# A change to a kernel

A Trainium2 kernel in raw Bass. Each change is traced through the code before it is run; then its result is given, and at the end why.

## The inputs

The reference program's inputs, by name, type and shape:

~~~text
x: float32 [128, 32, 128]
ctx_1024: float32 [128, 257, 128]
mask_BxS2_bk0: bool [128, 257]
mask_Bx1x1xS2_if1: int32 [128, 1, 1, 257]
L0_xattn_g1: float32 [128]
L0_xattn_b1: float32 [128]
L0_xattn_g2: float32 [128]
L0_xattn_b2: float32 [128]
L0_xattn_Wq: float32 [128, 1024]
L0_xattn_Wkv: float32 [128, 2048]
L0_xattn_Wout: float32 [1024, 128]
L0_attn_W_in: float32 [128, 128]
L0_attn_b_in: float32 [128]
L0_attn_W_gate: float32 [128, 128]
L0_attn_b_gate: float32 [128]
L0_attn_forget_lambda: float32 [128]
L0_ffn_w_gate: float32 [384, 128]
L0_ffn_w_up: float32 [384, 128]
L0_ffn_w_down: float32 [128, 384]
L1_xattn_W_q: float32 [128, 128]
L1_xattn_b_q: float32 [128]
L1_xattn_W_k: float32 [128, 128]
L1_xattn_b_k: float32 [128]
L1_xattn_W_v: float32 [128, 128]
L1_xattn_b_v: float32 [128]
L1_xattn_W_o: float32 [128, 128]
L1_xattn_b_o: float32 [128]
L1_attn_W_qkv: float32 [128, 384]
L1_attn_b_qkv: float32 [384]
L1_attn_W_proj: float32 [128, 128]
L1_attn_b_proj: float32 [128]
L1_ffn_gate_w: float32 [16, 128]
L1_ffn_w_gate_up: float32 [16, 128, 128]
L1_ffn_w_down: float32 [16, 64, 128]
L1_ffn_shared_w_gate: float32 [352, 128]
L1_ffn_shared_w_up: float32 [352, 128]
L1_ffn_shared_w_down: float32 [128, 352]
L1_ffn_shared_gate_w: float32 [1, 128]
~~~

## The kernel

This version passes the check below. Parts that the changes do not touch are left out, as marked.

~~~python
from contextlib import ExitStack
import numpy as np
import concourse.bass as bass
from concourse import mybir
F32 = mybir.dt.float32
BF16 = mybir.dt.bfloat16
F32R = mybir.dt.float32r
U8 = mybir.dt.uint8
I32 = mybir.dt.int32
ALU = mybir.AluOpType
ACT = mybir.ActivationFunctionType
AX = mybir.AxisListType
ds = bass.ds
P = 128
B, L, D = 128, 32, 128
N_CTX = 257
TOK = B * L
TILES = TOK // P
BPT = P // L
CH = 512
CHUNKS = TOK // CH
H = 16
DH0 = 64
DH1 = D // H
# ... lines 25 to 31 stand in the diff
NEG1 = 1e9
RNE = 12582912.0
QMAX = 32767.0
FF0 = 384
FB0 = FF0 // P
WBLK = 32
E_N, E_FF = 16, 64
PAIRS = E_N // 2
SH_FF = 352
SH_BLOCKS = [(0, 128), (128, 128), (256, 96)]
HI, LO = 0, 1
PASSES = ((LO, HI), (HI, LO), (HI, HI))
even = lambda n: n + n % 2
# ... lines 45 to 48 left out
def ln_stats(k, stack, name, extra=None):
    nc = k.nc
    n = TILES + (extra is not None)
    tile = lambda part: stack.enter_context(nc.sbuf_tensor(f"{name}_{part}", [P, n], F32))
    stats = k.stats[:, 0:n]
    mean, rstd, twice = tile("mean"), tile("rstd"), tile("twice")
    mean_sum, mean_diff, var, var_eps, inv, error, inner = (tile(part) for part in (
        "mean_sum", "mean_diff", "var", "var_eps", "inv", "error", "inner"))
    chain, inv_ready, root_ready = k.sem(f"{name}_chain"), k.sem(f"{name}_inv_ready"), k.sem(f"{name}_root_ready")
    with nc.Block() as block:
        @block.vector
        def _(dve):
# ... lines 61 to 63 left out
            first = int(extra is not None)
# ... lines 65 to 67 left out
            dve.wait_ge(chain, first + 3)
            nc.vector.tensor_scalar(mean[:], mean_sum[:], 0.5, None, ALU.mult).then_inc(chain, 1)
            nc.vector.scalar_tensor_tensor(mean_diff[:], mean_diff[:], 0.25, mean_diff[:], ALU.mult, ALU.mult).then_inc(chain, 1)
            dve.wait_ge(chain, first + 5)
            nc.vector.scalar_tensor_tensor(var[:], var[:], 1.0 / D, mean_diff[:], ALU.mult, ALU.add).then_inc(chain, 1)
            dve.wait_ge(chain, first + 6)
            def rsqrt(root, n, before):
                nc.vector.tensor_scalar(var_eps[:], var[:], EPS, None, ALU.add).then_inc(chain, 1)
                dve.wait_ge(chain, before + 1)
                nc.vector.reciprocal(inv[:], var_eps[:]).then_inc(inv_ready, 1)
# ... lines 78 to 85 left out
            if extra is not None:
                nc.vector.tensor_tensor(inner[:], rstd[:], rstd[:], ALU.mult).then_inc(chain, 1)
                dve.wait_ge(chain, first + 11)
                nc.vector.tensor_tensor(var[:], var[:], inner[:], ALU.mult).then_inc(chain, 1)
                dve.wait_ge(chain, first + 12)
                rsqrt(twice, 2, first + 12)
                nc.vector.tensor_tensor(twice[:], twice[:], rstd[:], ALU.mult).then_inc(chain, 1)
                dve.wait_ge(chain, first + 17)
# ... lines 94 to 99 left out
def layer_norm_T(k, name, yT):
    nc = k.nc
    with ExitStack() as stack:
# ... lines 103 to 105 left out
        z_ready, turned, copied = k.sem(f"{name}_z_ready"), k.sem(f"{name}_turned"), k.sem(f"{name}_copied")
        with nc.Block() as block:
            @block.vector
            def _(dve):
                with dve.Fori(0, CHUNKS // 4) as g:
                    for i in range(4):
# ... lines 112 to 117 left out
                        last.then_inc(z_ready, 1)
# ... lines 119 to 138 left out
def setup(k, io):
    nc = k.nc
    keep = k.keep
    sb = lambda name, shape, dt=F32: keep.enter_context(nc.sbuf_tensor(name, shape, dt))
    k.x = sb("x", [P, TILES * D])
    k.stats = sb("stats", [P, TILES + 1, 6])
    k.ident = sb("ident", [P, P])
# ... lines 146 to 166 left out
    ROWS = 12
# ... lines 168 to 171 left out
    k.A, k.U = (k.xattn0_weights.enter_context(nc.sbuf_tensor(n, [P, H, P], F32)) for n in ("A", "U"))
    with ExitStack() as stack:
        tb = lambda name, shape, dt=F32: stack.enter_context(nc.sbuf_tensor(name, shape, dt))
        rows = tb("rows", [ROWS, D])
# ... lines 176 to 190 left out
        turned, copied = k.sem("weights_turned"), k.sem("weights_copied")
        stats_ready = k.sem("x_stats_ready")
        rows_ready, mask_ready, mask_stored = k.sem("shared_gate_row"), k.sem("mask_ready"), k.sem("mask_stored")
        first = [(wkv0[:], io["L0_xattn_Wkv"]), (wq0[:], io["L0_xattn_Wq"]),
# ... lines 195 to 229 left out
        half = lambda t, h: t[DH0 * (h % 2):DH0 * (h % 2 + 1), h // 2, :]
        products = []
        for h in (0, 1, 8, 9):
            heads = range(h, h + 8, 2)
# ... lines 234 to 256 left out
        with nc.Block() as block:
# ... lines 258 to 285 left out
            def _(dve):
# ... lines 287 to 296 left out
                blocks = lambda a: a.rearrange("p j (n e) -> p (j n) e", e=WBLK)
# ... lines 298 to 347 left out
def wait(eng, sem, count):
    if not isinstance(count, int) or count > 0:
        eng.wait_ge(sem, count)
def wait_apart(k, eng, sem, count):
    eng.wait_ge(sem, count)
    eng.sem_inc(k.passed, 1)
# ... lines 354 to 361 left out
def live(g, j, ahead, n=B):
    return not isinstance(g, int) or 0 <= 8 * g + j + ahead < n
def xattn0_inputs(k, io, stack):
# ... lines 365 to 367 left out
    with ExitStack() as st:
        z2 = st.enter_context(nc.sbuf_tensor("lat_z2", [P, 2, 4, D], F32))
        lat = st.enter_context(nc.sbuf_tensor("lat_affine", [P, 2, 4, D], F32))
        tail = st.enter_context(nc.sbuf_tensor("ctx_tail_affine", [P, 2, D], F32))
        bank = [st.enter_context(nc.psum_tensor(f"lat_ps{u}", [P, CH], F32)) for u in range(2)]
        tail_ps = st.enter_context(nc.psum_tensor("lat_ps_tail", [P, P], F32))
        z2_ready, turned, copied = k.sem("lat_z2_ready"), k.sem("lat_turned"), k.sem("lat_copied")
        scaled, affine_ready, stored = k.sem("lat_scaled"), k.sem("lat_affine_ready"), [k.sem(f"lat_stored{u}") for u in range(2)]
        tail_z, tail_scaled, tail_turned, tail_stored = (k.sem(f"ctx_tail_{n}") for n in ("z", "scaled", "turned", "stored"))
# ... lines 377 to 379 left out
        with nc.Block() as block:
            @block.vector
            def _(dve):
                nc.vector.tensor_scalar(tail[:, 0, :], k.ctx_tail[:], mean[:, TILES:TILES + 1], rstd[:, TILES:TILES + 1],
                                        ALU.subtract, ALU.mult).then_inc(tail_z, 1)
                with dve.Fori(0, CHUNKS // 2) as g:
                    c = g * 2
                    for u in range(2):
# ... lines 388 to 395 left out
                        nc.vector.tensor_tensor(lat[:, u], z2[:, u], spread(k.g2), ALU.mult).then_inc(scaled, 1)
# ... lines 397 to 400 left out
            def _(pool):
                pool.wait_ge(tail_z, 1)
                nc.gpsimd.tensor_tensor(tail[:, 0, :], tail[:, 0, :], k.g1[:], ALU.mult).then_inc(tail_scaled, 1)
                pool.wait_ge(tail_scaled, 1)
                nc.gpsimd.tensor_tensor(tail[:, 1, :], tail[:, 0, :], k.b1[:], ALU.add).then_inc(tail_scaled, 1)
                with pool.Fori(0, CHUNKS // 2) as g:
                    c = g * 2
                    for u in range(2):
                        pool.wait_ge(scaled, c + (u + 1))
                        nc.gpsimd.tensor_tensor(lat[:, u], lat[:, u], spread(k.b2), ALU.add).then_inc(affine_ready, 1)
            @block.tensor
            def _(pe):
# ... lines 413 to 422 left out
                nc.tensor.transpose(tail_ps[:], tail[:, 1, :], k.ident[:]).then_inc(tail_turned, 1)
            @block.scalar
            def _(act):
                act.sem_inc(copied, 2)
                with act.Fori(0, CHUNKS // 2) as g:
                    c = g * 2
                    for u in range(2):
                        act.wait_ge(turned, c + (u + 3))
                        nc.scalar.activation(k.latT[:, ds((c + u) * CH, CH)], bank[u][:], ACT.Identity, bias=k.b2c,
                                             scale=k.g2c).then_inc(copied, 1)
                act.wait_ge(copied, CHUNKS + 2)
            @block.sync
            def _(sp):
                for u in range(2):
                    sp.sem_inc(stored[u], 16)
                with sp.Fori(0, CHUNKS // 2) as g:
                    c = g * 2
                    for u in range(2):
                        sp.wait_ge(affine_ready, c + (u + 1))
                        sp.dma_start(k.lat_dram[ds((c + u) * CH, CH), :].rearrange("(t p) d -> p t d", p=P),
                                     lat[:, u]).then_inc(stored[u], 16)
                sp.wait_ge(tail_scaled, 2)
                sp.dma_start(k.ctx_tail_dram, tail[:, 1, :]).then_inc(tail_stored, 16)
def xattn0(k, io):
    nc = k.nc
    with ExitStack() as stack:
        xattn0_inputs(k, io, stack)
        sb = lambda name, shape, dt=F32: stack.enter_context(nc.sbuf_tensor(name, shape, dt))
        psum = lambda name: stack.enter_context(nc.psum_tensor(name, [P, CH], F32))
        sem = k.sem
        raw = sb("a_raw", [P, 8, 2, D])
        stats, mv = sb("a_stats", [P, 2, 2, 6]), sb("a_mv", [P, 2, 2, 2])
        var, rstd = sb("a_var", [P, 2, 2]), sb("a_rstd", [P, 2, 2])
        z = sb("a_z", [P, 2, 2, D])
        xn = sb("a_xn", [P, 8, 2, D])
        tail = sb("a_tail", [P, 8, D])
        xnT = sb("a_xnT", [P, 2, 8, even(KEYS0)], F32R)
        kept = sb("a_kept", [P, 2, BPT, N_CTX], BF16)
        bias = sb("a_bias", [P, 8, KEYS0])
# ... lines 462 to 473 stand in the diff
        raw_loaded = [sem(f"a_raw_loaded{j}") for j in range(8)]
        kept_loaded = [sem(f"a_kept_loaded{u}") for u in range(2)]
        tail_loaded = [sem(f"a_tail_loaded{u}") for u in range(2)]
        stats_ready, mv_ready, var_ready, rstd_ready = sem("a_stats_ready"), sem("a_mv_ready"), sem("a_var_ready"), sem("a_rstd_ready")
        z_ready, scaled, xn_ready = sem("a_z_ready"), sem("a_scaled"), sem("a_xn_ready")
# ... lines 479 to 493 stand in the diff
        with nc.Block() as block:
            @block.sync
            def _(sp):
                def load_raw(g, j):
                    sp.dma_start(raw[:, j % 8], io["ctx_1024"][ds(g * 8 + j, 1), 0:2 * P, :].rearrange(
                        "b (t p) d -> p (b t) d", p=P)).then_inc(raw_loaded[j % 8], 16)
# ... lines 500 to 505 stand in the diff
                        wait(sp, z_ready, s + 1)
                        load_raw(g + 1, j)
# ... lines 508 to 522 stand in the diff
                    sp.wait_ge(stored, count)
                sp.wait_ge(zeroed, 1)
                run_steps(sp, step, LEAD)
# ... lines 526 to 549 stand in the diff
                        wait(pool, masked, s * 4 + 8 - 4)
                        lat = k.latT[:, ds((t + 2) * P, P)].rearrange("p (b l) -> p b l", l=L)
                        last = k.tailT[:, ds((t + 2) * BPT, BPT)].unsqueeze(2)
                        lat_half, last_half = ((lambda half, r=r: xnT[:, half, slots, r]) for r in (slice(2 * P, 2 * P + L), slice(KEYS0 - 1, KEYS0)))
                        nc.gpsimd.tensor_copy(lat_half(HI), lat)
                        nc.gpsimd.tensor_copy(last_half(HI), last).then_inc(keys_hi, 1)
                        wait_apart(k, pool, keys_hi, t + 3)
                        nc.gpsimd.tensor_tensor(lat_half(LO), lat, lat_half(HI), ALU.subtract)
                        nc.gpsimd.tensor_tensor(last_half(LO), last, last_half(HI), ALU.subtract)
                        wait_apart(k, pool, kept_loaded[u], (g + 2) * 16)
                        nc.gpsimd.tensor_scalar(bias[:, slots, 0:2 * P], kept[:, u, :, 0:2 * P], NEG0, -NEG0, ALU.mult, ALU.add)
                        nc.gpsimd.tensor_scalar(bias[:, slots, KEYS0 - 1:KEYS0], kept[:, u, :, 2 * P:N_CTX], NEG0, -NEG0,
                                                ALU.mult, ALU.add).then_inc(keys_ready, 1)
                run_steps(pool, step, LEAD)
# ... lines 564 to 628 stand in the diff
                        wait_apart(k, dve, x_added, t)
                        tile_stats(k, t - 1).then_inc(x_stats_ready, 1)
                dve.wait_ge(zeroed, 1)
                run_steps(dve, step, LEAD, LAG)
                dve.wait_ge(x_stats_ready, TILES)
# ... lines 634 to 676 stand in the diff
                            wait(act, proj_ready, t)
                        nc.scalar.activation(oT[:, :, b * L:(b + 1) * L].rearrange("p (f h) l -> p f h l", f=2),
                                             out_ps[:, :, 0:2 * P].rearrange("p f (h l) -> p f h l", l=L), ACT.Copy).then_inc(oT_ready, 1)
                run_steps(act, step, LEAD, LAG)
# ... lines 681 to 728 stand in the diff
                    t = tile_of(g, j)
                    wait(pe, q_copied, (t + ahead) * 4 + hg)
                    for h in range(4):
                        last = nc.tensor.matmul(q_ps[:, h * P:(h + 1) * P], k.A[:, 4 * hg + h, :],
                                                k.latT[:, ds((t + ahead) * P, P)], start=True, stop=True)
# ... lines 734 to 764 stand in the diff
                            last = nc.tensor.transpose(ctx_ps[:, kt * P:(kt + 1) * P], xn[:, n, kt, :], k.ident[:])
                        last.then_inc(ctx_turned, 1)
                    if here:
                        values(g, j, 1)
                        tail_values(g, j)
                run_steps(pe, step, LEAD, LAG)
    k.xattn0_weights.close()
def rglru0(k, io):
    nc = k.nc
    with ExitStack() as stack:
        sb = lambda name, shape: stack.enter_context(nc.sbuf_tensor(name, shape, F32))
        psum = lambda name: stack.enter_context(nc.psum_tensor(name, [P, CH], F32))
        sem = k.sem
# ... lines 778 to 780 left out
        ln_ps = [psum("r_ln0"), psum("r_ln1")]
        z_ready, ln_turned, ln_copied = sem("r_ln_z_ready"), sem("r_ln_turned"), sem("r_ln_copied")
# ... lines 783 to 786 left out
        in_ps, rec_ps = [psum("r_in0"), psum("r_in1")], [psum("r_rec0"), psum("r_rec1")]
        hT_ps = [psum("r_hT0"), psum("r_hT1")]
        gates_done, gates_read, chain = sem("r_gates_done"), sem("r_gates_read"), sem("r_softplus_chain")
        with nc.Block() as block:
            @block.tensor
            def _(pe):
# ... lines 793 to 798 left out
                for c in range(CHUNKS):
                    pe.wait_ge(z_ready, c + 1)
# ... lines 801 to 808 left out
            def _(act):
                def gates(c):
# ... lines 811 to 813 left out
                    nc.scalar.activation(alpha[:, cols], rec_ps[c % 2][:], ACT.Sigmoid, bias=k.b_gate).then_inc(gates_read, 1)
                act.wait_ge(chain, 1)
                nc.scalar.activation(sp_[:, 1:2], sp_[:, 0:1], ACT.Exp, scale=-1.0).then_inc(chain, 1)
                for c in range(CHUNKS):
                    act.wait_ge(ln_turned, c + 1)
                    nc.scalar.activation(yT[:, c * CH:(c + 1) * CH], ln_ps[c % 2][:], ACT.Copy).then_inc(ln_copied, 1)
# ... lines 820 to 824 left out
                nc.scalar.activation(alpha[:], alpha[:], ACT.Exp, scale=sp_[:, 5:6]).then_inc(gates_read, 1)
                act.wait_ge(gates_read, CHUNKS + 1)
            @block.vector
            def _(dve):
                size, e, q, q2, t, rate = (sp_[:, j:j + 1] for j in range(6))
                nc.vector.scalar_tensor_tensor(size, k.lam, -1.0, k.lam, ALU.mult, ALU.max).then_inc(chain, 1)
                for c in range(CHUNKS):
# ... lines 832 to 836 left out
                    last.then_inc(z_ready, 1)
# ... lines 838 to 840 left out
                nc.vector.reciprocal(q, q).then_inc(chain, 1)
# ... lines 842 to 856 left out
        squared, rooted, beta_ready, drive_ready, cleared, scanned, turned, added = (
            sem(f"r_{n}") for n in ("squared", "rooted", "beta_ready", "drive_ready", "cleared", "scanned", "turned", "added"))
# ... lines 859 to 930 left out
def tensor_scale(k, name, stack, maxima, factor=None):
# ... lines 932 to 934 left out
    chain, turned = k.sem(f"{name}_chain"), k.sem(f"{name}_turned")
    with ExitStack() as st:
        rows = st.enter_context(nc.sbuf_tensor(f"{name}_rows", [P, n, P], F32))
        rows_ps = st.enter_context(nc.psum_tensor(f"{name}_rows_ps", [P, CH], F32))
        with nc.Block() as block:
            @block.vector
            def _(dve):
# ... lines 942 to 947 left out
                scaled = 3
                if factor is not None:
                    nc.vector.tensor_scalar(q[:, 1], q[:, 1], factor, None, ALU.mult).then_inc(chain, 1)
                    scaled = 4
# ... lines 952 to 966 left out
def ffn0(k, io):
    nc = k.nc
    with ExitStack() as stack:
        sb = lambda name, shape: stack.enter_context(nc.sbuf_tensor(name, shape, F32))
        sem = k.sem
# ... lines 972 to 975 left out
        W = 2 * CH
        ITEMS = FB0 * TOK // W
        part = sb("f_part", [P, 3, W])
        gs_max, o_max = sb("f_gs_max", [P, 1, ITEMS]), sb("f_o_max", [P, 1, ITEMS])
        [(step, inv)] = tensor_scale(k, "f_y", stack, yT[:].unsqueeze(1))
        with ExitStack() as st:
# ... lines 982 to 985 left out
            scaled, y_ready, y_hi, y_lo, w_hi, w_lo = (sem(f"f_{n}") for n in ("y_scaled", "y_ready", "y_hi", "y_lo", "w_hi", "w_lo"))
# ... lines 987 to 990 left out
            with nc.Block() as block:
                @block.scalar
                def _(act):
                    def scale(c):
# ... lines 995 to 1163 left out
        down_ps, turn_ps = ([stack.enter_context(nc.psum_tensor(f"f_{n}{u}", [P, CH], F32)) for u in range(2)] for n in ("down", "turn"))
        x_stats_ready, o_scaled, o_quantised, down_done, down_copied, turned, added = (
            sem(f"f_{n}") for n in ("x_stats_ready", "o_scaled", "o_quantised", "down_done", "down_copied", "turned", "added"))
# ... lines 1167 to 1229 left out
def xattn1(k, io):
    nc = k.nc
    sem = k.sem
    with ExitStack() as stack:
        sb = lambda name, shape, dt=F32: stack.enter_context(nc.sbuf_tensor(name, shape, dt))
        q_all = sb("b_q", [P, TOK])
        tailT = sb("b_tailT", [P, B])
        with ExitStack() as st:
# ... lines 1238 to 1241 left out
            z_ready, ln_turned, ln_copied = sem("b_ln_z_ready"), sem("b_ln_turned"), sem("b_ln_copied")
            tail, v_tail = (st.enter_context(nc.sbuf_tensor(n, [B, D], F32)) for n in ("b_tail", "b_v_tail"))
            q_ps = [st.enter_context(nc.psum_tensor(f"b_q_ps{u}", [P, CH], F32)) for u in range(2)]
            tail_ps, v_ps = (st.enter_context(nc.psum_tensor(n, [P, P], F32)) for n in ("b_tail_ps", "b_v_tail_ps"))
# ... lines 1246 to 1304 left out
        bias = sb("b_bias", [P, 8, N_CTX])
# ... lines 1306 to 1309 left out
        neg = sb("b_neg", [P, 2, GROUPS, N_CTX])
        nmax = sb("b_nmax", [P, 2, GROUPS])
        prob = sb("b_prob", [P, 4, GROUPS, N_CTX])
        rsum, rinv = sb("b_rsum", [P, 4, GROUPS]), sb("b_rinv", [P, 4, GROUPS])
        probT = sb("b_probT", [P, 2, CH])
# ... lines 1315 to 1317 left out
        oT_sum, oT = sb("b_oT_sum", [P, P]), sb("b_oT", [P, P])
        psum = lambda name: stack.enter_context(nc.psum_tensor(name, [P, CH], F32))
        score_ps = [psum(f"b_score{g}") for g in range(GROUPS)]
        turn_ps = [psum("b_turn0"), psum("b_turn1")]
        out_ps, in_ps = psum("b_out"), psum("b_in")
        proj_ps = out_ps[:, P:2 * P]
        raw_loaded = [sem(f"b_raw_loaded{j}") for j in range(8)]
        kept_loaded, v_rows_loaded = ([sem(f"b_{n}_loaded{u}") for u in range(2)] for n in ("kept", "v_rows"))
        in_turned, in_copied, keys_ready, q_ready = sem("b_in_turned"), sem("b_in_copied"), sem("b_tile_keys_ready"), sem("b_q_ready")
        k_done, k_ready, v_done, v_ready = (sem(f"b_{n}") for n in ("k_done", "k_ready", "v_done", "v_ready"))
        scored, masked, exped, rinv_ready = (sem(f"b_{n}") for n in ("scored", "masked", "exped", "rinv_ready"))
        turned, probT_ready = [sem(f"b_turned{n}") for n in range(2)], [sem(f"b_probT_ready{n}") for n in range(2)]
        out_ready, weight_ready, last_ready, own_ready, sum_ready, oT_ready, proj_ready, x_added = (
            sem(f"b_{n}") for n in ("out_ready", "weight_ready", "last_ready", "own_ready", "sum_ready", "oT_ready",
                                    "proj_ready", "x_added"))
        x_stats_ready, biased = sem("b_x_stats_ready"), sem("b_biased")
        LEAD, LAG = 5, 2
        def tile_of(g, j, ahead=0):
            return g * 2 + (j + ahead) // 4
# ... lines 1337 to 1456 left out
                def exp(g, j, grp):
                    s, n, par = g * 8 + j, (j + 2) % 4, j % 2
                    act.wait_ge(masked, s * 4 + (9 + grp))
                    nc.scalar.activation(prob[:, n, grp, :], neg[:, par, grp, :], ACT.Exp, bias=nmax[:, par, grp:grp + 1],
                                         scale=-1.0, accum_out=rsum[:, n, grp:grp + 1]).then_inc(exped, 1)
# ... lines 1462 to 1490 left out
                def score(g, j):
                    s, n, tile = g * 8 + j, (j + 2) % 4, (j + 2) // 4 % 2
                    pe.wait_ge(k_ready, s + 3)
                    if n == 0:
                        pe.wait_ge(q_ready, tile_of(g, j, 2) + 1)
                    wait(pe, masked, s * 4 + 8)
                    for grp in range(GROUPS):
                        rows = slice(grp * 32, grp * 32 + 32)
                        last = nc.tensor.matmul(score_ps[grp][:, 0:N_CTX], qbd[rows, tile, n], kT[rows, n, :], start=True, stop=True)
                    last.then_inc(scored, 1)
                def turn(g, j, kt):
                    for grp in range(GROUPS):
                        last = nc.tensor.transpose(turn_ps[kt][:, grp * P:(grp + 1) * P],
                                                   prob[:, j % 4, grp, kt * P:(kt + 1) * P], k.ident[:])
                    last.then_inc(turned[kt], 1)
                def values(g, j, kt):
                    s = g * 8 + j
                    pe.wait_ge(probT_ready[kt], s + 1)
                    for grp in range(GROUPS):
                        rows = slice(grp * 32, grp * 32 + 32)
                        last = nc.tensor.matmul(out_ps[rows, 0:P], v[:, j, kt, rows], probT[:, kt, grp * P:(grp + 1) * P],
                                                start=False, stop=(kt == 1), skip_group_check=True)
                    return last
# ... lines 1514 to 1577 left out
    sem = k.sem
    POOL_HEADS = 12
    with ExitStack() as stack:
        sb = lambda name, shape, dt=F32: stack.enter_context(nc.sbuf_tensor(name, shape, dt))
        psum = lambda name: stack.enter_context(nc.psum_tensor(name, [P, CH], F32))
# ... lines 1583 to 1588 left out
        rmax, rsum, rinv = sb("s_rmax", [P, H]), sb("s_rsum", [P, H]), sb("s_rinv", [P, 2, H])
        probT, out, oT = sb("s_probT", [P, GROUPS, P]), sb("s_out", [P, 2, D]), sb("s_oT", [P, P])
        query_row, mask_row = sb("s_query_row", [L, P], BF16), sb("s_mask_row", [L, H, L], BF16)
        y_ps, qk_ps, v_ps, turn_ps, out_ps, proj_ps = (psum(f"s_{n}_ps") for n in ("y", "qk", "v", "turn", "out", "proj"))
        score_ps = [psum("s_score0"), psum("s_score1")]
        rows_ready, z_ready, y_turned, y_ready, qk_done, q_ready, keys_ready, spread_pool, spread_act, v_done, v_ready, biased = (
            sem(f"s_{n}") for n in ("rows_ready", "z_ready", "y_turned", "y_ready", "qk_done", "q_ready", "keys_ready", "spread_pool",
                                    "spread_act", "v_done", "v_ready", "biased"))
        scored, max_ready, shift_ready, exped, sum_ready, rinv_ready, turned, probT_ready = (
            sem(f"s_{n}") for n in ("scored", "max_ready", "shift_ready", "exped", "sum_ready", "rinv_ready", "turned", "probT_ready"))
        out_done, out_ready, out_turned, oT_ready, proj_done, x_added = (
            sem(f"s_{n}") for n in ("out_done", "out_ready", "out_turned", "oT_ready", "proj_done", "x_added"))
        x_stats_ready = sem("s_x_stats_ready")
        LEAD, LAG = 5, 2
# ... lines 1603 to 1763 left out
        last = nc.tensor.matmul(out, w(a), x(b), start=(start and n == 0), stop=(stop and n == len(PASSES) - 1))
# ... lines 1765 to 1767 left out
    sem = k.sem
    GRP = CH // P
    with ExitStack() as stack:
        sb = lambda name, shape, dt=F32: stack.enter_context(nc.sbuf_tensor(name, shape, dt))
        psum = lambda name: stack.enter_context(nc.psum_tensor(name, [P, CH], F32))
        logitT = sb("mr_logitT", [E_N, 2, CH])
        logits, rest, marked, first, second = (sb(f"mr_{n}", [P, TILES, E_N]) for n in ("logits", "rest", "marked", "first", "second"))
# ... lines 1775 to 1779 left out
        routed, copied, turned, gathered, y_hi, y_lo, loaded, w_hi, w_lo = (
            sem(f"mr_{n}") for n in ("routed", "copied", "turned", "gathered", "y_hi", "y_lo", "loaded", "w_hi", "w_lo"))
# ... lines 1782 to 1790 left out
                def turn(c, u):
                    pe.wait_ge(gathered, c + (u + 1))
                    wait_apart(k, pe, copied, c + (u + 3))
                    for j in range(GRP):
                        last = nc.tensor.transpose(token_ps[u][:, j * E_N:(j + 1) * E_N], logitT[:, u, j * P:(j + 1) * P],
                                                   k.ident[0:E_N, 0:E_N])
                    last.then_inc(turned, 1)
# ... lines 1798 to 1933 left out
    sem = k.sem
# ... lines 1935 to 1937 left out
        sb = lambda name, shape: stack.enter_context(nc.sbuf_tensor(name, shape, F32))
# ... lines 1939 to 1957 left out
        psum = lambda name: stack.enter_context(nc.psum_tensor(name, [P, CH], F32))
        act_in, mul_in = ([psum(f"m_{n}{u}") for u in range(2)] for n in ("g", "h"))
        gated_ps, expert_ps, shared_ps, turn_ps = (psum(f"m_{n}") for n in ("gated", "expert", "shared", "turn"))
# ... lines 1961 to 1968 left out
        experts_copied, shared_taken, total_ready, turned, x_added = (
            sem(f"m_{n}") for n in ("experts_copied", "shared_taken", "total_ready", "turned", "x_added"))
        rows = lambda j: P if j < PAIRS else SH_BLOCKS[j - PAIRS][1]
# ... lines 1972 to 2124 left out
    def sem(name):
        k.in_use.append(nc.alloc_semaphore(name=name))
        return k.in_use[-1]
    k.sem = sem
    k.keep0 = nc.dram_tensor("keep0", [B, N_CTX], BF16, kind="Internal").ap()
    k.keep1 = nc.dram_tensor("keep1", [B, N_CTX], BF16, kind="Internal").ap()
    k.lat_dram = nc.dram_tensor("latents_normalised", [TOK, D], F32, kind="Internal").ap()
    k.ctx_tail_dram = nc.dram_tensor("ctx_tail_normalised", [B, D], F32, kind="Internal").ap()
# ... lines 2133 to 2176 left out
def kernel(**inputs):
# ... lines 2178 to 2183 left out
    for name, a in {**inputs, **constants()}.items():
# ... lines 2185 to 2188 left out
        io[name] = nc.dram_tensor(f"in_{name}", a.shape, _mybir.dt.from_np(a.dtype), kind="ExternalInput").ap()
# ... lines 2190 to 2193 left out
~~~

## The check

Each version is built for the chip and then run in the instruction-level simulator with its race detector on. The run must end, and the outputs must be finite and agree with the reference within bounds. A version can fail by a data race, a semaphore race, a deadlock, NaN or inf, wrong values, a read of memory that it has not written, or a refusal by the build. The simulator fills memory that was never written with NaN and refuses most reads of bytes that still belong to an earlier tile.

## Change 1, to the kernel above

~~~diff
--- before.py
+++ after.py
@@ -25,7 +25,7 @@
 GROUPS = 4
 HG = H // GROUPS
 KEYS0 = N_CTX + L
-TAIL0 = L + 1
+N_BLOCKS = 2 * P // L
 HALF = P // 2
 EPS = 1e-5
 NEG0 = 3e38
@@ -462,12 +462,12 @@
         qT = sb("a_qT", [P, 2, 2, BPT, H, L], F32R)
         neg = sb("a_neg", [P, GROUPS, KEYS0])
         nmax = sb("a_nmax", [P, 2, GROUPS])
-        prob = sb("a_prob", [P, 2, GROUPS, KEYS0])
-        prob_tail = sb("a_prob_tail", [P, 2, 2, 2, HALF])
+        prob = sb("a_prob", [P, 2, GROUPS, (N_BLOCKS + 2) * L])
+        blocks, tail_blocks = sb("a_blocks", [P, 2, 4, 2, GROUPS, L]), sb("a_tail_blocks", [P, 2, 2, GROUPS, L])
+        probT, tail_probT = sb("a_probT", [P, 2, 4, 2, P]), sb("a_tail_probT", [P, 2, 2, P])
         rsum, rinv = sb("a_rsum", [P, 2, GROUPS]), sb("a_rinv", [P, 2, GROUPS])
-        probT = sb("a_probT", [P, 3, CH])
         oT = sb("a_oT", [P, H, P])
-        score_ps, turn_ps = [psum("a_score0"), psum("a_score1")], [psum("a_turn0"), psum("a_turn1")]
+        score_ps = [psum(f"a_score{grp}") for grp in range(GROUPS)]
         out_ps = stack.enter_context(nc.psum_tensor("a_out", [P, 2, CH], F32))
         ctx_ps, q_ps = psum("a_ctx"), psum("a_q")
         proj_ps = ctx_ps[:, 2 * P:2 * P + D]
@@ -479,15 +479,16 @@
         ctx_turned, xnT_hi, xnT_ready, keys_hi, keys_ready = (sem(f"a_{n}") for n in ("ctx_turned", "xnT_hi", "xnT_ready", "tile_keys_hi", "tile_keys_ready"))
         q_ready, q_hi, q_copied = sem("a_q_ready"), sem("a_q_hi"), sem("a_q_copied")
         scored, masked, exped, rinv_ready, prob_ready = (sem(f"a_{n}") for n in ("scored", "masked", "exped", "rinv_ready", "prob_ready"))
-        turned, probT_ready = [sem(f"a_turned{n}") for n in range(3)], [sem(f"a_probT_ready{n}") for n in range(3)]
+        blocks_ready = sem("a_blocks_ready")
+        probT_loaded, tail_probT_loaded = ([sem(f"a_{n}_loaded{u}") for u in range(2)] for n in ("probT", "tail_probT"))
         out_ready, oT_ready, proj_ready, x_added = (sem(f"a_{n}") for n in ("out_ready", "oT_ready", "proj_ready", "x_added"))
-        zeroed, tail_prob_ready = sem("a_zeroed"), sem("a_tail_prob_ready")
+        zeroed = sem("a_zeroed")
         x_stats_ready = sem("a_x_stats_ready")
-        LEAD, LAG = 5, 1
+        LEAD, LAG = 6, 1
         def tile_of(g, j, ahead=0):
             return g * 2 + (j + ahead) // 4
         def quarter(b):
-            return (1, b + 1) if b < 3 else (2, 0)
+            return (1, b + 2) if b < 2 else (2, b - 2)
         def q_half(g, j, half):
             ahead, hg = quarter(j % 4)
             return qT[:, half, (j // 4 + ahead) % 2, :, 4 * hg:4 * hg + 4, :].rearrange("p b h l -> p h b l")
@@ -500,6 +501,18 @@
                 def load_kept(t, u):
                     sp.dma_start(kept[:, u], k.keep0[ds(t * BPT, BPT), :].unsqueeze(0).broadcast_to([P, BPT, N_CTX]))\
                         .then_inc(kept_loaded[u], 16)
+                def spread_prob(g, j):
+                    s, n = g * 8 + j, (j + 1) % 2
+                    sp.wait_ge(blocks_ready, s + 2)
+                    wait(sp, out_ready, s)
+                    for i in range(4):
+                        heads = slice(i * L, (i + 1) * L)
+                        sp.dma_start(probT[:, n, i].rearrange("p t q -> p (t q)"),
+                                     blocks[heads, n].rearrange("c r t g l -> c r (t g l)")).then_inc(probT_loaded[n], 16)
+                    for i in range(4):
+                        heads, rows = slice(i * L, (i + 1) * L), slice(i // 2 * HALF, (i // 2 + 1) * HALF)
+                        sp.dma_start(tail_probT[rows, n, i % 2], tail_blocks[heads, n].rearrange("c r g l -> c r (g l)"))\
+                            .then_inc(tail_probT_loaded[n], 16)
                 def step(g, j):
                     s, t, u, b = g * 8 + j, tile_of(g, j), j // 4, j % 4
                     if live(g, j, 8):
@@ -508,15 +521,17 @@
                     if b == 0 and live(g, j, 8):
                         wait(sp, keys_ready, t + 1)
                         load_kept(t + 2, u)
+                    if live(g, j, 1):
+                        spread_prob(g, j)
                     if b == 3 and live(g, j, 8):
                         wait(sp, out_ready, s + 1)
                         rows = slice(4 * u, 4 * u + 4)
                         for first in (0, HALF):
-                            sp.dma_start(tail[first:first + L, rows, :], k.lat_dram[ds((t + 2) * P, P), :].rearrange(
+                            sp.dma_start(tail[first:first + 2 * L:2, rows, :], k.lat_dram[ds((t + 2) * P, P), :].rearrange(
                                 "(b l) d -> l b d", l=L)).then_inc(tail_loaded[u], 16)
-                            sp.dma_start(tail[first + L:first + L + 1, rows, :], k.ctx_tail_dram[ds((t + 2) * BPT, BPT), :].unsqueeze(0))\
+                            sp.dma_start(tail[first + 1:first + 2, rows, :], k.ctx_tail_dram[ds((t + 2) * BPT, BPT), :].unsqueeze(0))\
                                 .then_inc(tail_loaded[u], 16)
-                for j in range(3):
+                for j in range(8 - LEAD):
                     load_raw(0, j)
                 load_kept(0, 0)
                 for stored, count in k.latents_stored:
@@ -526,24 +541,24 @@
             @block.gpsimd
             def _(pool):
                 nc.gpsimd.memset(tail[:], 0.0)
-                nc.gpsimd.memset(prob_tail[:], 0.0)
+                nc.gpsimd.memset(prob[:, :, :, KEYS0:], 0.0)
                 for half in (HI, LO):
                     nc.gpsimd.tensor_copy(xnT[:, half, :, KEYS0:], k.zero[:].unsqueeze(1).broadcast_to([P, 8, even(KEYS0) - KEYS0]))
                 nc.gpsimd.memset(bias[:, :, 2 * P:2 * P + L], 0.0).then_inc(zeroed, 1)
                 spread = lambda a: a[:].unsqueeze(1).broadcast_to([P, 2, D])
                 def step(g, j):
                     s, t, u, b = g * 8 + j, tile_of(g, j), j // 4, j % 4
-                    if live(g, j, 4):
-                        n, par = (j + 4) % 8, j % 2
-                        pool.wait_ge(z_ready, s + 5)
+                    if live(g, j, 5):
+                        n, par = (j + 5) % 8, (j + 1) % 2
+                        pool.wait_ge(z_ready, s + 6)
                         nc.gpsimd.tensor_tensor(xn[:, n], z[:, par], spread(k.g1), ALU.mult).then_inc(scaled, 1)
-                        pool.wait_ge(scaled, s + 5)
+                        pool.wait_ge(scaled, s + 6)
                         nc.gpsimd.tensor_tensor(xn[:, n], xn[:, n], spread(k.b1), ALU.add).then_inc(xn_ready, 1)
-                    if live(g, j, 5):
-                        par = (j + 5) % 2
-                        wait_apart(k, pool, mv_ready, s + 6)
+                    if live(g, j, 6):
+                        par = j % 2
+                        wait_apart(k, pool, mv_ready, s + 7)
                         nc.gpsimd.tensor_scalar(var[:, par], mv[:, par, :, 1], EPS, None, ALU.add).then_inc(var_ready, 1)
-                        pool.wait_ge(var_ready, s + 6)
+                        pool.wait_ge(var_ready, s + 7)
                         nc.gpsimd.tensor_tensor(rstd[:, par], var[:, par], k.minus_half[:, 0:2], ALU.pow).then_inc(rstd_ready, 1)
                     if b == 3 and live(g, j, 8):
                         slots = slice(4 * u, 4 * u + 4)
@@ -564,65 +579,67 @@
             @block.vector
             def _(dve):
                 def mask(g, j, grp):
-                    s, n, par = g * 8 + j, (j + 1) % 8, (j + 1) % 2
+                    s, n, par = g * 8 + j, (j + 2) % 8, j % 2
                     if n % 4 == 0 and grp == 0:
-                        dve.wait_ge(keys_ready, tile_of(g, j, 1) + 1)
-                    wait_apart(k, dve, scored, s * 4 + (5 + grp))
+                        dve.wait_ge(keys_ready, tile_of(g, j, 2) + 1)
+                    wait_apart(k, dve, scored, s * 4 + (9 + grp))
                     nc.vector.tensor_tensor_reduce(
-                        out=neg[:, grp, :], in0=score_ps[grp % 2][:, 0:KEYS0], in1=bias[:, n, :], scale=-DH0 ** -0.5,
+                        out=neg[:, grp, :], in0=score_ps[grp][:, 0:KEYS0], in1=bias[:, n, :], scale=-DH0 ** -0.5,
                         scalar=3.4e38, op0=ALU.add, op1=ALU.min, accum_out=nmax[:, par, grp:grp + 1]).then_inc(masked, 1)
+                def turn_blocks(g, j):
+                    s, n = g * 8 + j, (j + 1) % 2
+                    dve.wait_ge(prob_ready, s + 2)
+                    wait(dve, out_ready, s)
+                    for kt in range(2):
+                        nc.vector.transpose(blocks[:, n, :, kt].rearrange("p r g l -> p g r l"),
+                                            prob[:, n, :, kt * P:(kt + 1) * P].rearrange("p g (c r) -> p g r c", r=4))
+                    nc.vector.transpose(tail_blocks[:, n].rearrange("p r g l -> p g r l"),
+                                        prob[:, n, :, 2 * P:2 * P + 2 * L].rearrange("p g (r c) -> p g r c", r=2)).then_inc(blocks_ready, 1)
                 def step(g, j):
                     s, t, u, b = g * 8 + j, tile_of(g, j), j // 4, j % 4
-                    if live(g, j, 1):
+                    if live(g, j, 2):
                         mask(g, j, 0)
                         mask(g, j, 1)
-                    if live(g, j, 0):
-                        dve.wait_ge(turned[0], s + 1)
-                        nc.vector.tensor_copy(probT[:, 0, :], turn_ps[0][:]).then_inc(probT_ready[0], 1)
                     if live(g, j, 1):
+                        turn_blocks(g, j)
+                    if live(g, j, 2):
                         mask(g, j, 2)
                         mask(g, j, 3)
-                    if live(g, j, 5):
-                        n, par = (j + 5) % 8, (j + 5) % 2
-                        dve.wait_ge(raw_loaded[n], (g + (j + 5) // 8 + 1) * 16)
+                    if live(g, j, 6):
+                        n, par = (j + 6) % 8, j % 2
+                        dve.wait_ge(raw_loaded[n], (g + (j + 6) // 8 + 1) * 16)
                         for kt in range(2):
                             last = nc.vector.bn_stats(stats[:, par, kt, :], raw[:, n, kt, :])
                         last.then_inc(stats_ready, 1)
-                    if live(g, j, 4):
-                        n, par = (j + 4) % 8, j % 2
-                        dve.wait_ge(rstd_ready, s + 5)
-                        wait(dve, xn_ready, s + 3)
+                    if live(g, j, 5):
+                        n, par = (j + 5) % 8, (j + 1) % 2
+                        dve.wait_ge(rstd_ready, s + 6)
+                        wait(dve, xn_ready, s + 4)
                         for kt in range(2):
                             last = nc.vector.tensor_scalar(z[:, par, kt, :], raw[:, n, kt, :], mv[:, par, kt, 0:1],
                                                            rstd[:, par, kt:kt + 1], ALU.subtract, ALU.mult)
                         last.then_inc(z_ready, 1)
-                    if live(g, j, 5):
-                        par = (j + 5) % 2
-                        wait_apart(k, dve, stats_ready, s + 6)
+                    if live(g, j, 6):
+                        par = j % 2
+                        wait_apart(k, dve, stats_ready, s + 7)
                         for kt in range(2):
                             last = nc.vector.bn_aggr(mv[:, par, kt, :], stats[:, par, kt, :])
                         last.then_inc(mv_ready, 1)
-                    if live(g, j, 1):
-                        par = (j + 1) % 2
-                        dve.wait_ge(exped, s * 4 + 8)
-                        nc.vector.reciprocal(rinv[:, par, :], rsum[:, par, :]).then_inc(rinv_ready, 1)
-                        dve.wait_ge(rinv_ready, s + 2)
-                        nc.vector.tensor_tensor(
-                            prob_tail[:, par, :, :, 0:TAIL0].rearrange("p i f n -> p f i n"),
-                            prob[:, par, :, 2 * P:KEYS0].rearrange("p (f i) n -> p f i n", f=2),
-                            rinv[:, par, :].rearrange("p (f i) -> p f i", f=2).unsqueeze(3).broadcast_to([P, 2, 2, TAIL0]),
-                            ALU.mult).then_inc(tail_prob_ready, 1)
                     if live(g, j, 4 * quarter(b)[0] - b):
                         dve.wait_ge(q_hi, (t + quarter(b)[0]) * 4 + (quarter(b)[1] + 1))
                         nc.vector.tensor_tensor(q_half(g, j, LO), q_ps[:].rearrange("p (h b l) -> p h b l", h=4, l=L),
                                                 q_half(g, j, HI), ALU.subtract).then_inc(q_copied, 1)
+                    if live(g, j, 2):
+                        par = j % 2
+                        dve.wait_ge(exped, s * 4 + 12)
+                        nc.vector.reciprocal(rinv[:, par, :], rsum[:, par, :]).then_inc(rinv_ready, 1)
                     if b == 0 and live(g, j, -1):
                         dve.wait_ge(proj_ready, t)
                         xt = k.x[:, ds((t - 1) * D, D)]
                         nc.vector.tensor_tensor(xt, proj_ps, xt, ALU.add).then_inc(x_added, 1)
-                    if live(g, j, 3):
-                        dve.wait_ge(xnT_hi, s + 4)
-                        n = (j + 3) % 8
+                    if live(g, j, 4):
+                        dve.wait_ge(xnT_hi, s + 5)
+                        n = (j + 4) % 8
                         nc.vector.tensor_tensor(xnT[:, LO, n, 0:2 * P], ctx_ps[:, 0:2 * P], xnT[:, HI, n, 0:2 * P],
                                                 ALU.subtract).then_inc(xnT_ready, 1)
                     if b == 0 and live(g, j, -1):
@@ -634,43 +651,30 @@
             @block.scalar
             def _(act):
                 def exp(g, j, grp):
-                    s, par = g * 8 + j, (j + 1) % 2
-                    act.wait_ge(masked, s * 4 + (5 + grp))
-                    nc.scalar.activation(prob[:, par, grp, :], neg[:, grp, :], ACT.Exp, bias=nmax[:, par, grp:grp + 1],
+                    s, par = g * 8 + j, j % 2
+                    act.wait_ge(masked, s * 4 + (9 + grp))
+                    nc.scalar.activation(prob[:, par, grp, 0:KEYS0], neg[:, grp, :], ACT.Exp, bias=nmax[:, par, grp:grp + 1],
                                          scale=-1.0, accum_out=rsum[:, par, grp:grp + 1]).then_inc(exped, 1)
-                def normalise(g, j, grp):
-                    part = prob[:, (j + 1) % 2, grp, 0:2 * P]
-                    return nc.scalar.activation(part, part, ACT.Copy, scale=rinv[:, (j + 1) % 2, grp:grp + 1])
                 def step(g, j):
                     s, t, u, b = g * 8 + j, tile_of(g, j), j // 4, j % 4
-                    if live(g, j, 1):
-                        exp(g, j, 0)
-                        exp(g, j, 1)
-                    if live(g, j, 0):
-                        act.wait_ge(turned[1], s + 1)
-                        nc.scalar.activation(probT[:, 1, :], turn_ps[1][:], ACT.Copy).then_inc(probT_ready[1], 1)
-                    if live(g, j, 1):
-                        exp(g, j, 2)
-                        exp(g, j, 3)
+                    if live(g, j, 2):
+                        for grp in range(GROUPS):
+                            exp(g, j, grp)
                     ahead, hg = quarter(b)
                     if live(g, j, 4 * ahead - b):
                         act.wait_ge(q_ready, (t + ahead) * 4 + (hg + 1))
                         nc.scalar.activation(q_half(g, j, HI), q_ps[:].rearrange("p (h b l) -> p h b l", h=4, l=L),
                                              ACT.Copy).then_inc(q_hi, 1)
-                    if live(g, j, 1):
-                        act.wait_ge(rinv_ready, s + 2)
-                        act.wait_ge(exped, s * 4 + 8)
-                        normalise(g, j, 0)
-                        normalise(g, j, 1)
-                    if live(g, j, 0):
-                        act.wait_ge(turned[2], s + 1)
-                        nc.scalar.activation(probT[:, 2, 0:2 * P], turn_ps[0][:, 0:2 * P], ACT.Copy).then_inc(probT_ready[2], 1)
-                    if live(g, j, 1):
-                        normalise(g, j, 2)
-                        normalise(g, j, 3).then_inc(prob_ready, 1)
-                    if live(g, j, 3):
-                        act.wait_ge(ctx_turned, s + 4)
-                        nc.scalar.activation(xnT[:, HI, (j + 3) % 8, 0:2 * P], ctx_ps[:, 0:2 * P], ACT.Copy).then_inc(xnT_hi, 1)
+                    if live(g, j, 4):
+                        act.wait_ge(ctx_turned, s + 5)
+                        nc.scalar.activation(xnT[:, HI, (j + 4) % 8, 0:2 * P], ctx_ps[:, 0:2 * P], ACT.Copy).then_inc(xnT_hi, 1)
+                    if live(g, j, 2):
+                        act.wait_ge(rinv_ready, s + 3)
+                        act.wait_ge(exped, s * 4 + 12)
+                        for grp in range(GROUPS):
+                            part = prob[:, j % 2, grp, 0:KEYS0]
+                            last = nc.scalar.activation(part, part, ACT.Copy, scale=rinv[:, j % 2, grp:grp + 1])
+                        last.then_inc(prob_ready, 1)
                     if live(g, j, 0):
                         act.wait_ge(out_ready, s + 1)
                         if b == 0:
@@ -681,48 +685,33 @@
             @block.tensor
             def _(pe):
                 def score(g, j, grp):
-                    s, n, un, bn = g * 8 + j, (j + 1) % 8, (j + 1) // 4 % 2, (j + 1) % 4
+                    s, n, un, bn = g * 8 + j, (j + 2) % 8, (j + 2) // 4 % 2, (j + 2) % 4
                     if grp == 0:
-                        pe.wait_ge(xnT_ready, s + 2)
+                        pe.wait_ge(xnT_ready, s + 3)
                         if bn == 0:
-                            pe.wait_ge(keys_ready, tile_of(g, j, 1) + 1)
-                            pe.wait_ge(q_copied, tile_of(g, j, 1) * 4 + 4)
-                    wait(pe, masked, s * 4 + (3 + grp))
+                            pe.wait_ge(keys_ready, tile_of(g, j, 2) + 1)
+                            pe.wait_ge(q_copied, tile_of(g, j, 2) * 4 + 4)
+                    wait(pe, masked, s * 4 + (5 + grp))
                     for p, (a, c) in enumerate(PASSES):
-                        last = nc.tensor.matmul(score_ps[grp % 2][:, 0:even(KEYS0)], qT[:, a, un, bn, 4 * grp:4 * grp + 4, :],
+                        last = nc.tensor.matmul(score_ps[grp][:, 0:even(KEYS0)], qT[:, a, un, bn, 4 * grp:4 * grp + 4, :],
                                                 xnT[:, c, n, :], start=(p == 0), stop=(p == len(PASSES) - 1))
                     last.then_inc(scored, 1)
-                def turn(g, j, kt):
-                    s = g * 8 + j
+                def values(g, j, kt):
+                    s, u = g * 8 + j, j % 2
                     if kt == 0:
-                        pe.wait_ge(prob_ready, s + 1)
-                        wait(pe, probT_ready[2], s)
-                    for grp in range(GROUPS):
-                        last = nc.tensor.transpose(turn_ps[kt][:, grp * P:(grp + 1) * P],
-                                                   prob[:, j % 2, grp, kt * P:(kt + 1) * P], k.ident[:])
-                    last.then_inc(turned[kt], 1)
-                def turn_tails(g, j):
-                    pe.wait_ge(tail_prob_ready, g * 8 + j + 1)
-                    wait_apart(k, pe, probT_ready[0], g * 8 + j + 1)
-                    for i in range(2):
-                        last = nc.tensor.transpose(turn_ps[0][:, i * P:(i + 1) * P], prob_tail[:, j % 2, i].rearrange("p f n -> p (f n)"), k.ident[:])
-                    last.then_inc(turned[2], 1)
-                def values(g, j, kt):
-                    s = g * 8 + j
-                    pe.wait_ge(probT_ready[kt], s + 1)
-                    if kt == 0:
+                        pe.wait_ge(probT_loaded[u], (g * 4 + (j // 2 + 1)) * 64)
                         wait(pe, oT_ready, s)
                     for half in range(2):
-                        nc.tensor.matmul(out_ps[:, half, 0:2 * P], xn[:, j, kt, :], probT[:, kt, half * 2 * P:(half + 1) * 2 * P],
+                        nc.tensor.matmul(out_ps[:, half, 0:2 * P], xn[:, j, kt, :], probT[:, u, 2 * half:2 * half + 2, kt, :],
                                          start=(kt == 0), stop=False)
                 def tail_values(g, j):
-                    s = g * 8 + j
-                    pe.wait_ge(probT_ready[2], s + 1)
+                    s, u = g * 8 + j, j % 2
+                    pe.wait_ge(tail_probT_loaded[u], (g * 4 + (j // 2 + 1)) * 64)
                     if j % 4 == 0:
                         pe.wait_ge(tail_loaded[j // 4], (g + 1) * 64)
                     for half in range(2):
                         rows = slice(half * HALF, (half + 1) * HALF)
-                        last = nc.tensor.matmul(out_ps[:, half, 0:2 * P], tail[rows, j, :], probT[rows, 2, 0:2 * P], start=False, stop=True)
+                        last = nc.tensor.matmul(out_ps[:, half, 0:2 * P], tail[rows, j, :], tail_probT[rows, u], start=False, stop=True)
                     last.then_inc(out_ready, 1)
                 def query(g, j):
                     ahead, hg = quarter(j % 4)
@@ -734,31 +723,25 @@
                     last.then_inc(q_ready, 1)
                 def step(g, j):
                     s, t, u, b = g * 8 + j, tile_of(g, j), j // 4, j % 4
-                    here, ahead = live(g, j, 0), live(g, j, 1)
-                    if ahead:
-                        score(g, j, 0)
-                        score(g, j, 1)
-                    if here:
-                        turn(g, j, 0)
-                        turn(g, j, 1)
-                    if ahead:
-                        score(g, j, 2)
-                        score(g, j, 3)
+                    here = live(g, j, 0)
+                    if live(g, j, 2):
+                        for grp in range(GROUPS):
+                            score(g, j, grp)
                     if live(g, j, 4 * quarter(b)[0] - b):
                         query(g, j)
                     if b == 0 and live(g, j, -1):
                         pe.wait_ge(oT_ready, s)
-                        wait(pe, xnT_ready, s + 3 if live(g, j, 2) else B)
-                        for h in range(H):
-                            last = nc.tensor.matmul(proj_ps, oT[:, h, :], k.U[:, h, :], start=(h == 0), stop=(h == H - 1))
+                        wait(pe, xnT_ready, s + 4 if live(g, j, 3) else B)
+                        for slot in range(H):
+                            last = nc.tensor.matmul(proj_ps, oT[:, slot, :], k.U[:, slot % GROUPS * HG + slot // GROUPS, :],
+                                                    start=(slot == 0), stop=(slot == H - 1))
                         last.then_inc(proj_ready, 1)
                     if here:
                         values(g, j, 0)
-                        turn_tails(g, j)
-                    if live(g, j, 3):
-                        n = (j + 3) % 8
-                        pe.wait_ge(xn_ready, s + 4)
-                        wait(pe, xnT_ready, s + 3)
+                    if live(g, j, 4):
+                        n = (j + 4) % 8
+                        pe.wait_ge(xn_ready, s + 5)
+                        wait(pe, xnT_ready, s + 4)
                         if b == 0:
                             wait(pe, x_added, t)
                         for kt in range(2):
~~~

### Trace

1. Hunks in order.
- Constants: `TAIL0` goes, `N_BLOCKS` = 8 comes.
- Buffers: `prob` is 320 wide. `prob_tail` goes. `blocks`, `tail_blocks`, `probT` and `tail_probT` are all new or reshaped. `score_ps` has four banks and `turn_ps` none.
- Semaphores: `turned`, `probT_ready`, `tail_prob_ready` leave; `blocks_ready`, `probT_loaded[2]`, `tail_probT_loaded[2]` enter. LEAD is 6 and `quarter` shifts.
- SP: `spread_prob`, interleaved tail rows, `8 - LEAD` first loads.
- Pool: the zeroed columns of `prob`; leads 4/5 become 5/6.
- DVE: `mask` leads by 2, `turn_blocks` is new, other leads grow by one.
- ACT: exp for s+2, normalise over 289 columns, context copy for s+4.
- PE: scores for s+2, no transposes of `prob`, `values` read DMA results, `U` is permuted.

2. Space. PSUM: 4 scores + 2 for `out_ps` + `ctx_ps` + `q_ps` = 8 banks, exactly full as before. SBUF: the old set is 9248 + 2048 + 6144 = 17440 bytes; the new one 10240 + 8192 + 2048 + 8192 + 2048 = 30720. Growth is 13280 bytes per partition. Visible large tiles (x, latT, A, U, qT, xnT and the rest) make about 176 KiB with these, against roughly 208 usable; other tiles are left out, so the total cannot be formed.

3. Is the key order right? Scores put head 4·grp+i, latent l on partition 32i+l. `turn_blocks` reads `(c r) -> r c` with r=4, so key kt·128+4c+r of group g lands at `blocks[32i+c, n, r, kt, g, l]`. The DMA walks c, r, then 256 elements into partition 4c+r of `probT[:, n, i]`. `xn[:, j, kt]` holds key kt·128+p on partition p. These agree. The source is 3-D and the destination 2-D, both 32768 elements with partitions in dim 0; the Skill does not state a shape-equality rule for a DMA.

4. Tail order. Key 256+32r+c goes to `tail_blocks[32i+c, n, r]` and then row 2c+r of half i//2, column block i%2. Latent c is loaded at `first + 2*c` by `tail[first:first + 2 * L:2, ...]`, and the context tail (r=1, c=0) at `first + 1`. Rows 3, 5, …, 63 meet keys 289 to 319. Those columns come from `memset(prob[:, :, :, KEYS0:], 0.0)`, ACT writes only `0:KEYS0`, and `tail` is zeroed too. DVE passes `zeroed` before its first step. No unwritten byte is read.

5. Head order at the output. Column block of `out_ps[:, half]` is (i%2, g, l), so slot = 4i+g. Its head is 4g+i, and `slot % GROUPS * HG + slot // GROUPS` gives 4g+i. Slot 6: i=1, g=2, head 9; the expression gives 2·4+1 = 9. The permutation is consistent.

6. Query lead. Query index is s+6 for every b: b=0 gives 4t+4+2, b=3 gives 4t+8+1. Tile 0 runs at s = -6…-3, and the first score, at s=-2, waits `q_copied` ≥ 4. Does query s=4t+2 overwrite `qT` parity t too early? Tile t's last score is item 4t+3 at step 4t+1, earlier on PE; matmuls complete in program order, and ACT writes only after `q_ready`. Safe.

7. Scores and `neg`. Score 4(s+2)+grp reuses its bank after mask 4(s+1)+grp: count 4s+5+grp, as written. Mask waits 4s+9+grp, and exp likewise. `neg` has one copy per group: can the mask of item s+3 overwrite it before exp of s+2 has read it? DVE's reciprocal at step s waits `exped` 4s+12, ahead of the next step's masks. For s=-2 that is 4. This closes it.

8. `prob` reuse. Exp of item s+2 overwrites item s, read by `turn_blocks` in step s-1. Exp needs a mask that stands after that transpose on DVE's strict FIFO. RAW: `prob_ready` ≥ s+2 counts item s+1, normalised at ACT step s-1. In-place normalising waits `exped` explicitly, and `rinv_ready` s+3 matches item s+2.

9. `blocks` and `probT`. Slot n at step s holds item s+1 and formerly item s-1. Both DVE and SP wait `out_ready` ≥ s, meaning item s-1's tail matmul finished. PE had waited on `probT_loaded` and `tail_probT_loaded` before that, so the old DMAs have ended as well. At s=-1 and s=0 no earlier user exists.

10. DMA counts. Four DMAs of 16 make 64 per item. Item s needs (4g+j//2+1)·64: item 0 64, item 1 64 on the other semaphore, item 9 (1·4+0+1)·64=320, item 127 4096. Could a later batch fill an earlier count? The DMA page of the Trainium skill warns of that when two DMAs in flight share a semaphore. Here all four of a batch are required, and the next batch on that parity issues only after `out_ready` shows the previous wait has passed.

11. Other rings. Pool writes `xn[(j+5)%8]` for item s+5 over item s-3: who orders it after `values(s-3)`? `z_ready` s+6 comes from DVE after `turn_blocks` of step s, which waited `out_ready` s. z waits `xn_ready` s+4, freeing item s+3's parity. `mv` and `rstd` alternate parities consistently; `raw_loaded` uses floor((s+6)/8)+1. `bias` and key columns for tile t+2 wait `masked` 4s+4, exactly items through s=4t+3.

12. The shared `ctx_ps` bank. Projection waits `xnT_ready` s+4, so item s+3's readers are done; at s=128 it waits B. At b=0 context transposes wait `x_added`, after DVE has read `proj_ps`. ACT reads only after `ctx_turned`, DVE after `xnT_hi`. No collision.

13. Deadlock. At step s, PE `values(s)` needs SP step s-1, which needs DVE's transpose of step s-1. DVE's transpose of step s needs ACT normalise s-1 and PE values s-1. PE context s+4 comes before ACT's context copy, and that before normalise; normalise needs the reciprocal, which DVE issues before its own wait on `xnT_hi`. At b=0 DVE reaches `x_added` without needing the context of this step. SP's `out_ready` s+1 at b=3 follows its spread of s+1, which rests on DVE step s. No cycle. `run_steps` is left out; steps from -6 with j=2 match the first loads 0 and 1 and the load of item 2.

14. Operand legality. The DVE transpose takes SBUF fp32 in 32×32 blocks on innermost runs of 32, and output partitions stay in their quadrant group, as step 3 uses. Matmul moving operands are 256 columns, tail operands start at 0 or 64 on both sides. The DMA partition step of 2 is in dim 0.

15. Forecast: no ordering or indexing fault shows. The riskiest new access is the `probT` rewrite by `spread_prob`, closed by `wait(sp, out_ready, s)`. What remains is a refusal over shapes or the unseen SBUF total. A pass is expected.

Verdict before the run: it passes the check (chance of passing: 77 in 100).

### Result

The version passed the check. It also gave the right result on a Trainium2 chip.

## Why change 1 passed

A near version failed with a data race:

~~~text
RaceCondition: Single-core race (core 0)
WRITE(a_blocks) without proper synchronization with prior op READ(a_blocks) that updates a_probT_loaded1 to 3984, but this WRITE only waited on a_probT_loaded1 >= 3968. The prior op is SDMA packets on HWDGE queue of SP (qSPDynamicHW) engines 0,1,2,3,4,5,6,7,8,9,10,11,12,13,14,15 (#1333 on engine 0).
Prior Instruction I-1183 :  SP DMACopy wait:S[a_out_ready]>=124 out=[dt.float32@a_probT_set+1024:[[2048, 128], [1, 1], [1, 256]]] in=[dt.float32@a_blocks_set+1024:[[2048, 32], [256, 4], [1, 256]]] queue=qSPDynamicHW mode=Copy oob_is_err=True cce_op=AluOpType.bypass single_packet=False ant_dge_precooked=False  update:S[a_probT_loaded1]+=16
[cut]
~~~

From that version to this one:

~~~diff
--- before.py
+++ after.py
@@ -590,4 +590,5 @@
                     s, n = g * 8 + j, (j + 1) % 2
                     dve.wait_ge(prob_ready, s + 2)
+                    wait(dve, out_ready, s)
                     for kt in range(2):
                         nc.vector.transpose(blocks[:, n, :, kt].rearrange("p r g l -> p g r l"),
~~~

The weakest place is the reuse of `blocks`, which has two slots. At step s, `turn_blocks` writes the slot of item s+1, and `spread_prob`'s DMAs for item s-1 may still be reading that slot. `wait(dve, out_ready, s)` closes it. `out_ready` ≥ s means that item s-1's tail matmuls ended, and PE issued them only after the full `probT_loaded` and `tail_probT_loaded` counts.

The near version lacks only that line. Its prior DMA waits `a_out_ready` ≥ 124, so it spreads item 125. Its update to 3984 is that batch's first 16 past 62·64 = 3968. The unnamed WRITE is likely the transpose for item 127 at step 126.

Through step 125 the order holds without the line. `mask(g, j, 0)` comes first and waits `scored`, and PE scores after the previous step's `values`. At step 126 `live(g, j, 2)` is false, so no mask runs. `prob_ready` ≥ 128 then carries only ACT's earlier `out_ready` ≥ 125, hence 3968. With the line, `out_ready` ≥ 126 implies 63·64 = 4032, the whole batch.

The message gives the deciding rule, and the DMA page agrees: the full completion count frees bytes that a DMA reads, a partial one does not.

The trace in hindsight. The forecast was right. Step 9 decided it: it names `out_ready` ≥ s on DVE and follows it through PE to both load semaphores. Only step 14 is loose: its 256 columns fits the value matmuls, while the score matmuls move `even(KEYS0)` = 290, also within one bank. Recounted: growth 30720 - 17440 = 13280 bytes; item 9 waits 320 and item 127 waits 4096; slot 6 is head 9.

Step 15 picked the `probT` rewrite as riskiest, while the near version broke at `blocks`. No step asked what orders step 126, where the masks have stopped.

Step 2's SBUF total and step 13's `run_steps` rested on left-out lines. The pass settles both, along with the DMA shape doubt of step 3.

To carry over. When DMAs read a double-buffered tile that a compute engine rewrites, check the drain steps of the pipeline separately: a wait in another stage may order the rewrite in every step until that stage stops running.
